# A change to a kernel

A Trainium2 kernel in Tile for eight cores. Each change is traced through the code before it is run; then its result is given, and at the end why.

## The inputs

From the reference program:

~~~python
kernel_name = 'mk_pixart_resid_d1_seqx_r8_bc4d80'
~~~

The reference program's inputs, by name, type and shape, before any split over the cores:

~~~text
x: bfloat16 [16, 128, 128]
ctx_1024: bfloat16 [16, 128, 128]
cond_1024: bfloat16 [16, 128]
L0_xcond_fusion_W: bfloat16 [128, 256]
L0_xcond_fusion_b: bfloat16 [128]
L0_xcond_ln_gamma: bfloat16 [128]
L0_xcond_ln_beta: bfloat16 [128]
L0_ffn_Wq: bfloat16 [128, 128]
L0_ffn_bq: bfloat16 [128]
L0_ffn_Wk: bfloat16 [128, 128]
L0_ffn_bk: bfloat16 [128]
L0_ffn_Wv: bfloat16 [128, 128]
L0_ffn_bv: bfloat16 [128]
L0_ffn_Wo: bfloat16 [128, 128]
L0_ffn_bo: bfloat16 [128]
L0_ffn_router_w: bfloat16 [128, 1]
L0_ffn_router_b: bfloat16 [1]
L0_ffn_W1: bfloat16 [4, 128, 512]
L0_ffn_b1: bfloat16 [4, 512]
L0_ffn_W2: bfloat16 [4, 512, 128]
L0_ffn_b2: bfloat16 [4, 128]
L0_ffn_ln1_g: bfloat16 [128]
L0_ffn_ln1_b: bfloat16 [128]
L0_ffn_ln2_g: bfloat16 [128]
L0_ffn_ln2_b: bfloat16 [128]
~~~

## The kernel

This version passes the check below.

~~~python
import numpy as np
import ml_dtypes
from concourse import mybir
ACT = mybir.ActivationFunctionType
OP = mybir.AluOpType
AX = mybir.AxisListType
BF = mybir.dt.bfloat16
F16 = mybir.dt.float16
F32 = mybir.dt.float32
I32 = mybir.dt.int32
P = 128
EPS = 1e-5
NB = 2
BIG = 1e30
_CORES = ("core_a", "core_b", "hbm")
def input_shard_spec():
    return {"x": (_CORES, None, None)}
R_COND, R_GAM, R_BET, R_FB, R_BV, R_BO, R_RW, R_G1, R_B1, R_B2 = 0, 4, 5, 6, 7, 8, 9, 10, 11, 12
NA, NBV = 6, 7
NV = NA + NBV
def _consts():
    eye = np.eye(P, dtype=np.float32)
    cen = eye - 1.0 / P
    return np.concatenate([eye, cen, -cen], 1).astype(np.float16)
def _consts2():
    t = np.zeros((P, 3 * P), np.float32)
    t[0, 0:P] = 1.0
    for c in range(2):
        t[c, P + c * P:P + (c + 1) * P] = 1.0
    return t.astype(np.float16)
def _masks():
    t = np.zeros((P, 4, P), np.float32)
    for e in range(4):
        t[e, e] = -BIG
    return t.reshape(P, 4 * P).astype(ml_dtypes.bfloat16)
def _chunksel():
    t = np.zeros((P, 4, P), np.float32)
    for c in range(4):
        t[32 + c, c] = 1.0
    return t.reshape(P, 4 * P).astype(ml_dtypes.bfloat16)
def _consts32():
    t = np.zeros((P, 8), np.float32)
    for p in range(P):
        t[p, (p % 64) // 16] = 1.0
    t[:4, 4] = [0, 1, 2, 3]
    return t
HOPS = {"PA": 197, "PD": 197, "DP": 176, "AP": 163, "AD": 152, "DA": 152, "DD": 127, "AA": 127, "AG": 61, "DG": 68,
        "GD": 70, "GA": 70, "GP": 110, "PP": 0, "GG": 60, "PG": 150}
class Sched:
    def __init__(self):
        self.free = {}
        self.events = {}
        self.units = {}
        self.fill = lambda gap: None
    def start(self, s, eng):
        return max(s[0] + (HOPS.get(s[4] + eng, 110) if s[4] else 0), self.free.get(eng, 0))
    def pick(self, s):
        y = s[1]
        if y[0] == "X":
            return min(((e, d) for e, d in y[1]), key=lambda o: self.start(s, o[0]) + o[1])
        return (y[1], y[2]) if y[0] == "F" else y
    def run(self, gens, starts, prio):
        live = []
        for i, g in enumerate(gens):
            s = [starts[i], None, g, prio[i], None]
            if self.advance(s, None):
                live.append(s)
        while live:
            moved = False
            for s in list(live):
                y = s[1]
                if y[0] == "W" and y[1] in self.events:
                    s[0], s[4] = max(s[0], self.events[y[1]]), None
                    moved = True
                    if not self.advance(s, None):
                        live.remove(s)
            if moved:
                continue
            for s in sorted(live, key=lambda s: s[0] + s[3]):
                if s[1][0] == "Q" and self.units[s[1][1]]:
                    u = min(self.units[s[1][1]])
                    self.units[s[1][1]].remove(u)
                    if u[0] > s[0]:
                        s[0], s[4] = u[0], None
                    moved = True
                    if not self.advance(s, u[1]):
                        live.remove(s)
                    break
            if moved:
                continue
            ready = [s for s in live if s[1][0] not in "WQ"]
            s = min(ready, key=lambda s: self.start(s, self.pick(s)[0]) + s[3])
            eng, dur = self.pick(s)
            st = self.start(s, eng)
            if eng == "P":
                self.fill(st - self.free.get(eng, 0))
            self.free[eng] = st + dur
            if s[1][0] != "F":
                s[0], s[4] = st + dur, eng
            if not self.advance(s, eng):
                live.remove(s)
            if eng == "P":
                self.fill(None)
    def advance(self, s, val):
        try:
            y = s[2].send(val)
            while y[0] in "SR":
                if y[0] == "S":
                    self.events[y[1]] = s[0] + 150
                else:
                    self.units[y[1]].append((s[0] + 150, y[2]))
                y = next(s[2])
            s[1] = y
            return True
        except StopIteration:
            return False
def kernel(tc, ins, outs):
    nc = tc.nc
    out = outs[0]
    V, S, PE, G = nc.vector, nc.scalar, nc.tensor, nc.gpsimd
    ctab = nc.inline_tensor(_consts(), "ctab")
    ctab2 = nc.inline_tensor(_consts2(), "ctab2")
    ctab32 = nc.inline_tensor(_consts32(), "ctab32")
    cmask = nc.inline_tensor(_masks(), "cmask")
    csel = nc.inline_tensor(_chunksel(), "csel")
    with tc.sbuf_pool(name="w", bufs=1) as wp, tc.sbuf_pool(name="t", bufs=2) as tp, tc.psum_pool(name="ps", bufs=1) as pp:
        def bank(i, name):
            return pp.tile([P, 512], F32, name=name, tag=f"k{i}", bufs=1)
        dz = wp.tile([P, 512], F16, name="dz")
        V.memset(dz[:], 0.0)
        warm = [bank(6, "warm0"), 0]
        def dummy(n):
            if warm[0] is not None:
                PE.matmul(warm[0][:, 0:n], lhsT=dz[:, 0:P], rhs=dz[:, 0:n], start=True, stop=True)
        def fill(gap):
            if gap is not None and gap > 120:
                for _ in range(min(int(gap * 0.45 / 56), 40)):
                    dummy(P)
        x_t = wp.tile([P, NB, P], BF, name="x_t")
        nc.sync.dma_start(out=x_t[:], in_=ins["x"].rearrange("b s h -> s b h"))
        cc = wp.tile([P, 3 * P], F16, name="cc")
        nc.scalar.dma_start(out=cc[:], in_=ctab[:])
        ident, cen, cneg = (cc[:, i * P:(i + 1) * P] for i in range(3))
        wctx = wp.tile([P, 4, P], BF, name="wctx")
        nc.sync.dma_start(out=wctx[:], in_=ins["ctx_1024"][0:4].rearrange("l h i -> h l i"))
        vA = wp.tile([NA, P], BF, name="vA")
        vB = wp.tile([NBV, P], BF, name="vB")
        def vload(eng, nm, t, r):
            src = ins[nm]
            src = src[:].unsqueeze(0) if len(src.shape) == 1 else src[:, :].rearrange("a b -> b a")
            eng.dma_start(out=t[r:r + 1, :], in_=src)
        nc.sync.dma_start(out=vA[0:4, :], in_=ins["cond_1024"][0:4, :])
        vload(nc.scalar, "L0_xcond_ln_gamma", vA, R_GAM)
        vload(nc.scalar, "L0_xcond_ln_beta", vA, R_BET)
        S.preload_act_table_set("sigmoid_and_others")
        for i, nm in enumerate(("L0_xcond_fusion_b", "L0_ffn_bv", "L0_ffn_bo", "L0_ffn_router_w", "L0_ffn_ln1_g", "L0_ffn_ln1_b", "L0_ffn_ln2_b")):
            if i >= 4:
                vload(nc.sync, nm, vB, i)
        cc2 = wp.tile([P, 3 * P], F16, name="cc2")
        nc.sync.dma_start(out=cc2[:], in_=ctab2[:])
        onesr, sel2 = cc2[:, 0:P], cc2[:, P:3 * P]
        fw = wp.tile([P, 2, P], BF, name="fw")
        nc.sync.dma_start(out=fw[:], in_=ins["L0_xcond_fusion_W"].rearrange("h (d i) -> h d i", d=2))
        wqkvo = wp.tile([P, 4, P], BF, name="wqkvo")
        for i, nm in ((3, "L0_ffn_Wo"), (0, "L0_ffn_Wq"), (1, "L0_ffn_Wk"), (2, "L0_ffn_Wv")):
            nc.sync.dma_start(out=wqkvo[:, i, :], in_=ins[nm][:, :])
        c32 = wp.tile([P, 8], F32, name="c32")
        nc.sync.dma_start(out=c32[:], in_=ctab32[:])
        qkb = wp.tile([P, 2, 8, 16], BF, name="qkb")
        V.memset(qkb[:], 0.0)
        V.memset(qkb[0:2, 1, :, 8:9], 1.0)
        nc.sync.dma_start(out=qkb[0:2, 0, :, 0:8], in_=ins["L0_ffn_bq"].rearrange("(g h d) -> g h d", g=2, h=8))
        nc.sync.dma_start(out=qkb[0:2, 1, :, 0:8], in_=ins["L0_ffn_bk"].rearrange("(g h d) -> g h d", g=2, h=8))
        rb = wp.tile([4, 1], BF, name="rb")
        nc.sync.dma_start(out=rb[:], in_=ins["L0_ffn_router_b"][:].unsqueeze(0).broadcast_to([4, 1]))
        b1m = wp.tile([P, 4, P], BF, name="b1m")
        nc.sync.dma_start(out=b1m[:].rearrange("p e f -> p (e f)"), in_=cmask[:])
        nc.sync.dma_start(out=b1m[32:36, :, :], in_=ins["L0_ffn_b1"].rearrange("e (c f) -> c e f", c=4))
        nmr = []
        for b in range(NB):
            t = wp.tile([P, 4, P], BF, name=f"nmr{b}")
            nc.sync.dma_start(out=t[:].rearrange("p e f -> p (e f)"), in_=csel[:])
            nmr.append(t)
        b2r = wp.tile([P, P], BF, name="b2r")
        G.memset(b2r[:], 0.0)
        nc.sync.dma_start(out=b2r[0:4, :], in_=ins["L0_ffn_b2"][:, :])
        g2b = wp.tile([P, P], BF, name="g2b")
        nc.sync.dma_start(out=g2b[:], in_=ins["L0_ffn_ln2_g"][:].unsqueeze(0).broadcast_to([P, P]))
        w1 = wp.tile([P, 4, 512], BF, name="w1")
        nc.sync.dma_start(out=w1[:], in_=ins["L0_ffn_W1"].rearrange("e i f -> i e f"))
        w2 = wp.tile([P, 4, 4, P], BF, name="w2")
        nc.sync.dma_start(out=w2[:], in_=ins["L0_ffn_W2"].rearrange("e (c f) h -> f e c h", c=4))
        mhalf = wp.tile([P, 2], F32, name="mhalf")
        G.memset(mhalf[:], -0.5)
        epsc = wp.tile([P, 1], F32, name="epsc")
        G.memset(epsc[:], EPS)
        msched = tc.manual_schedule(engines={mybir.EngineType.PE, mybir.EngineType.Activation, mybir.EngineType.DVE, mybir.EngineType.Pool})
        msched.__enter__()
        for _ in range(7):
            dummy(512)
        mvs = wp.tile([P, NB, 2], F32, name="mvs")
        vex = wp.tile([P, NB], F32, name="vex")
        rsx = wp.tile([P, NB], F32, name="rsx")
        xT = wp.tile([P, NB, P], F16, name="xT")
        xhT = wp.tile([P, NB, P], F16, name="xhT")
        wT = wp.tile([P, 4, P], BF, name="wT")
        vc = wp.tile([P, NV], F32, name="vc")
        vcb = wp.tile([P, NV], BF, name="vcb")
        nub = wp.tile([P, 4], F32, name="nub")
        gam = vc[:, R_GAM:R_GAM + 1]
        betb = vcb[:, R_BET:R_BET + 1]
        wg = wp.tile([P, 3, P], F16, name="wg")
        cg = wp.tile([P, P], F16, name="cg")
        ub = wp.tile([P, 4], F32, name="ub")
        cbr = wp.tile([P, P], F16, name="cbr")
        V.memset(cbr[:], 0.0)
        pw = bank(7, "pw")
        def xln(b):
            st = tp.tile([P, 6], F32, name=f"stx{b}")
            yield "D", 202
            V.bn_stats(out=st[:], in_=x_t[:, b, :])
            yield "D", 75
            V.bn_aggr(out=mvs[:, b, :], in_=st[:])
            yield "D", 69
            V.tensor_scalar(out=vex[:, b:b + 1], in0=mvs[:, b, 1:2], scalar1=EPS, scalar2=None, op0=OP.add)
            yield "G", 505
            G.tensor_tensor(out=rsx[:, b:b + 1], in0=vex[:, b:b + 1], in1=mhalf[:, 0:1], op=OP.pow)
            yield "S", f"xpow{b}"
            xh = tp.tile([P, P], F16, name=f"xh{b}")
            yield "D", 223
            V.tensor_scalar(out=xh[:], in0=x_t[:, b, :], scalar1=mvs[:, b, 0:1], scalar2=rsx[:, b:b + 1], op0=OP.subtract, op1=OP.mult)
            pt = bank(2 * b, f"pt{b}")
            yield "P", 110
            PE.matmul(pt[:, 0:P], lhsT=xh[:], rhs=ident, start=True, stop=True)
            yield "D", 198
            V.tensor_copy(out=xhT[:, b, :], in_=pt[:, 0:P])
            yield from layer0(b)
            yield "S", f"gates{b}"
        def prep_w0():
            yield "P", 440
            for l in range(4):
                PE.matmul(pw[:, l * P:(l + 1) * P], lhsT=wctx[:, l, :], rhs=ident, start=True, stop=True)
            yield "A", 158
            S.copy(out=wT[:, 0, :], in_=pw[:, 0:P])
            pv = bank(5, "pv")
            yield "P", 30
            PE.matmul(pv[:, 0:NA], lhsT=vA[:], rhs=ident[0:NA, 0:NA], start=True, stop=True)
            yield "D", 75
            V.tensor_copy(out=vc[:, 0:NA], in_=pv[:, 0:NA])
            yield "D", 69
            V.tensor_scalar(out=nub[:, 0:1], in0=vc[:, 0:1], scalar1=-1.0, scalar2=None, op0=OP.mult)
            yield "D", 69
            V.tensor_copy(out=vcb[:, 0:NA], in_=vc[:, 0:NA])
            yield from prep_gru()
        def prep_dma():
            yield "W", "xpow1"
            for i, nm in enumerate(("L0_xcond_fusion_b", "L0_ffn_bv", "L0_ffn_bo", "L0_ffn_router_w")):
                yield "G", 510
                vload(nc.gpsimd, nm, vB, i)
        def prep_vb():
            pv = bank(7, "pv2")
            yield "P", 30
            PE.matmul(pv[:, 0:NBV], lhsT=vB[:], rhs=ident[0:NBV, 0:NBV], start=True, stop=True)
            yield "D", 75
            V.tensor_copy(out=vc[:, NA:NV], in_=pv[:, 0:NBV])
            yield "D", 69
            V.tensor_copy(out=vcb[:, NA:NV], in_=vc[:, NA:NV])
        def prep_gru():
            yield "A", 300
            S.copy(out=wT[:, 1:4, :], in_=pw[:, P:4 * P].rearrange("p (l h) -> p l h", l=3))
            yield "D", 160
            V.tensor_scalar(out=cg[:], in0=cen, scalar1=gam, scalar2=None, op0=OP.mult)
            yield "D", 230
            V.tensor_scalar(out=wg[:], in0=wT[:, 1:4, :], scalar1=gam, scalar2=None, op0=OP.mult)
            pb = bank(7, "pb")
            yield "P", 120
            for l in range(1, 4):
                PE.matmul(pb[:, l:l + 1], lhsT=wT[:, l, :], rhs=betb, start=True, stop=True)
            PE.matmul(pb[0:1, P:2 * P], lhsT=betb, rhs=cen, start=True, stop=True)
            yield "D", 70
            V.tensor_tensor(out=ub[:, 1:4], in0=pb[:, 1:4], in1=vc[:, 1:4], op=OP.add)
            yield "D", 70
            V.tensor_scalar(out=nub[:, 1:4], in0=ub[:, 1:4], scalar1=-1.0, scalar2=None, op0=OP.mult)
            yield "D", 200
            V.tensor_copy(out=cbr[0:1, :], in_=pb[0:1, P:2 * P])
            yield "S", "wgru"
        bankB = {}
        hcrF = {}
        def gates(b, d, l, pu, i):
            a = tp.tile([P, P], F32, name=f"a{b}{d}", tag=f"a{b}{d}")
            ac = tp.tile([P, P], F32, name=f"ac{b}{d}", tag=f"ac{b}{d}")
            th = tp.tile([P, P], F32, name=f"th{b}{d}", tag=f"th{b}{d}")
            nb_ = tp.tile([P, P], F32, name=f"nb{b}{d}", tag=f"nb{b}{d}")
            yield "A", 251
            S.activation(out=a[:], in_=pu, func=ACT.Sigmoid, bias=nub[:, l:l + 1], scale=-1.0)
            yield "F", "D", 135
            V.tensor_scalar(out=ac[:], in0=a[:], scalar1=1e-8, scalar2=None, op0=OP.max)
            yield "A", 251
            S.activation(out=th[:], in_=pu, func=ACT.Tanh, bias=ub[:, l:l + 1] if l else vc[:, 0:1], scale=1.0)
            yield "R", "u", i
            yield "D", 202
            V.scalar_tensor_tensor(out=nb_[:], in0=a[:], scalar=1.0, in1=th[:], op0=OP.subtract, op1=OP.mult)
            return ac, nb_
        def after(b, d, l, ac, nb_, hprev):
            g = 2 * b + d
            h = tp.tile([P, P], F16, name=f"h{b}{d}", tag=f"h{b}{d}")
            rv = slice(None, None, -1) if d else slice(None)
            pB = bankB[g]
            ft, tk = pB[:, 2 * P:3 * P], pB[:, 0:P]
            if l > 0:
                yield "F", "P", 240
                PE.matmul(ft, lhsT=cg[:], rhs=hprev[:], start=True, stop=False)
                PE.matmul(ft, lhsT=cbr[:], rhs=onesr, start=False, stop=False)
                PE.matmul(tk, lhsT=hprev[:], rhs=cg[:], start=False, stop=False)
                PE.matmul(tk, lhsT=onesr, rhs=cbr[:], start=False, stop=False)
            yield "D", 316
            V.tensor_tensor_scan(out=h[:, rv], data0=ac[:, rv], data1=nb_[:, rv], initial=0.0, op0=OP.mult, op1=OP.add)
            yield "P", 120
            PE.matmul(ft, lhsT=cneg, rhs=h[:], start=(l == 0), stop=False)
            PE.matmul(tk, lhsT=h[:], rhs=cneg, start=False, stop=True)
            jk = tp.tile([P, P + 1], BF, name=f"jk{b}{d}", tag=f"jk{b}{d}")
            ve = tp.tile([P, 1], F32, name=f"ve{b}{d}", tag=f"ve{b}{d}")
            r = tp.tile([P, 1], F16, name=f"r{b}{d}", tag=f"r{b}{d}")
            hs = tp.tile([P, P], F32, name=f"hs{b}{d}", tag=f"hs{b}{d}")
            yield "A", 251
            S.activation(out=jk[:], in_=pB[:, 0:P + 1], func=ACT.Square, scale=P ** -0.5, accum_out=ve[:])
            yield "F", "A", 158
            S.copy(out=hs[:], in_=ft)
            yield "G", 505
            G.tensor_tensor(out=r[:], in0=ve[:], in1=mhalf[:, 0:1], op=OP.pow)
            i = yield "Q", "u"
            yield "P", 60
            pu = bank(i, f"pr{b}{d}{l}")
            PE.matmul(pu[:, 0:P], lhsT=r[:, 0:1].broadcast_to([P, P]), rhs=ident, start=True, stop=True)
            hn = tp.tile([P, P], F16, name=f"hcr{b}{d}", tag=f"hcr{b}{d}")
            yield "D", 202
            V.tensor_tensor(out=hn[:], in0=pu[:, 0:P], in1=hs[:], op=OP.mult)
            if l == 3:
                yield "R", "u", i
                return hn
            yield "P", 60
            PE.matmul(pu[:, P:2 * P], lhsT=wg[:, l, :], rhs=hn[:], start=True, stop=True)
            return hn, pu[:, P:2 * P], i
        shared0 = {}
        def layer0(b):
            i = yield "Q", "u"
            yield "P", 60
            pu = bank(i, f"pu0{b}")
            PE.matmul(pu[:, 0:P], lhsT=wT[:, 0, :], rhs=xhT[:, b, :], start=True, stop=True)
            shared0[b] = yield from gates(b, 0, 0, pu[:, 0:P], i)
        def stream(b, d):
            g = 2 * b + d
            yield "W", f"gates{b}"
            yield "W", "wgru"
            if g not in bankB:
                bankB[g] = bank(g, f"pB{g}")
                V.memset(bankB[g][:, P:P + 1], float(np.sqrt(P * EPS)))
            hn, pu, i = yield from after(b, d, 0, *shared0[b], None)
            for l in range(1, 4):
                ac, nb_ = yield from gates(b, d, l, pu, i)
                if l == 3:
                    yield "S", f"tanh{g}"
                    hn = yield from after(b, d, l, ac, nb_, hn)
                else:
                    hn, pu, i = yield from after(b, d, l, ac, nb_, hn)
            hcrF[g] = hn
            yield "S", f"h{g}"
        fT = wp.tile([P, 2, P], BF, name="fT")
        fgt = wp.tile([P, 2, P], F16, name="fgt")
        fgc = wp.tile([P, 2, P], F16, name="fgc")
        fcol = wp.tile([P, 1], F16, name="fcol")
        woT = wp.tile([P, P], BF, name="woT")
        woc = wp.tile([P, P], F16, name="woc")
        rows = wp.tile([P, 3, P], F16, name="rows")
        G.memset(rows[:], 0.0)
        wpad = wp.tile([P, 2, 16, 16], BF, name="wpad")
        rb32 = wp.tile([4, 1], F32, name="rb32")
        nmx, va, mks = [], [], []
        for b in range(NB):
            mks.append(wp.tile([P, P], BF, name=f"mk{b}"))
            G.memset(mks[b][:], 0.0)
            nmx.append(wp.tile([P, 2, 8, 16], BF, name=f"nmx{b}"))
            va.append(wp.tile([P, 16, 9], BF, name=f"va{b}"))
        def prep_late():
            pf = bank(7, "pf")
            yield "P", 352
            for d in range(2):
                PE.matmul(pf[:, d * P:(d + 1) * P], lhsT=fw[:, d, :], rhs=ident, start=True, stop=True)
                PE.matmul(pf[:, (2 + d) * P:(3 + d) * P], lhsT=fw[:, d, :], rhs=cen, start=True, stop=True)
            yield "A", 264
            S.copy(out=fT[:], in_=pf[:, 0:2 * P].rearrange("p (d h) -> p d h", d=2))
            yield "A", 358
            S.activation(out=fgc[:], in_=pf[:, 2 * P:4 * P].rearrange("p (d h) -> p d h", d=2), func=ACT.Copy, scale=gam)
            yield "D", 200
            V.tensor_scalar(out=fgt[:], in0=fT[:], scalar1=gam, scalar2=None, op0=OP.mult)
            pf2 = bank(7, "pf2")
            yield "P", 110
            PE.matmul(pf2[:, 0:P], lhsT=wqkvo[:, 3, :], rhs=ident, start=True, stop=True)
            for d in range(2):
                PE.matmul(pf2[:, P:P + 1], lhsT=fT[:, d, :], rhs=betb, start=(d == 0), stop=(d == 1))
            yield "D", 70
            V.tensor_tensor(out=fcol[:], in0=pf2[:, P:P + 1], in1=vc[:, R_FB:R_FB + 1], op=OP.add)
            yield "A", 158
            S.copy(out=woT[:], in_=pf2[:, 0:P])
            pr = bank(7, "pr")
            yield "P", 60
            PE.matmul(pr[:, 0:P], lhsT=woT[:], rhs=cen, start=True, stop=True)
            yield "A", 158
            S.copy(out=woc[:], in_=pr[:, 0:P])
            yield "P", 385
            PE.matmul(pr[0:1, P:2 * P], lhsT=fcol[:], rhs=cen, start=True, stop=True)
            PE.matmul(pr[0:1, 2 * P:3 * P], lhsT=fcol[:], rhs=ident, start=True, stop=False)
            PE.matmul(pr[0:1, 2 * P:3 * P], lhsT=vcb[:, R_B2:R_B2 + 1], rhs=ident, start=False, stop=True)
            PE.matmul(pr[0:1, 3 * P:4 * P], lhsT=vcb[:, R_BO:R_BO + 1], rhs=cen, start=True, stop=False)
            PE.matmul(pr[0:1, 3 * P:4 * P], lhsT=vcb[:, R_BV:R_BV + 1], rhs=woc[:], start=False, stop=True)
            yield "A", 400
            S.copy(out=rows[0:1].rearrange("p c h -> p (c h)"), in_=pr[0:1, P:4 * P])
            yield "S", "late"
        def prep_pool():
            yield "G", 500
            G.memset(wpad[:], 0.0)
            for i in range(2):
                yield "G", 230
                G.tensor_copy(out=wpad[:, i, :, 0:8], in_=wqkvo[:, i, :].rearrange("p (h d) -> p h d", d=8))
            for b in range(NB):
                yield "G", 300
                G.memset(nmx[b][:], 0.0)
                G.memset(va[b][:, :, 8:9], 1.0)
            yield "G", 100
            G.tensor_copy(out=rb32[:], in_=rb[:])
        def xtrans(b):
            pt = bank(7, f"ptx{b}")
            yield "P", 60
            PE.matmul(pt[:, 0:P], lhsT=x_t[:, b, :], rhs=ident, start=True, stop=True)
            yield "A", 158
            S.copy(out=xT[:, b, :], in_=pt[:, 0:P])
        def chain(*gens):
            for g in gens:
                yield from g
        def exp_table():
            for g in range(4):
                yield "W", f"tanh{g}"
            yield "A", 1283
            S.preload_act_table_set("natural_log_exp_and_others")
            yield "S", "table"
        qps, kps, kms, qp2s, srcTs, x1bs, pos, p1s, x3s, hTs, pk2s = ({} for _ in range(11))
        ys = [wp.tile([P, P], BF, name=f"y{b}") for b in range(NB)]
        every = [wp.tile([P, 8, P], BF, name=f"every{b}") for b in range(NB)]
        sc = 8 ** -0.5
        def rsq(b, nm, var):
            l = tp.tile([P, 1], F32, name=f"l{nm}{b}")
            r = tp.tile([P, 1], F32, name=f"r{nm}{b}")
            yield "A", 188
            S.activation(out=l[:], in_=var, func=ACT.Ln, bias=epsc[:], scale=1.0)
            yield "A", 94
            S.activation(out=r[:], in_=l[:], func=ACT.Exp, scale=-0.5)
            return r
        def fuse(b):
            yield "W", "late"
            yield "W", f"h{2 * b}"
            yield "W", f"h{2 * b + 1}"
            h0, h1 = hcrF[2 * b], hcrF[2 * b + 1]
            p2 = bankB[2 * b]
            yield "P", 230
            PE.matmul(p2[:, 0:P], lhsT=xT[:, b, :], rhs=cen, start=True, stop=False)
            PE.matmul(p2[:, 0:P], lhsT=onesr, rhs=rows[:, 0, :], start=False, stop=False)
            PE.matmul(p2[:, 0:P], lhsT=h0[:], rhs=fgc[:, 0, :], start=False, stop=False)
            PE.matmul(p2[:, 0:P], lhsT=h1[:], rhs=fgc[:, 1, :], start=False, stop=True)
            jk = tp.tile([P, P + 1], BF, name=f"jkf{b}")
            ve = tp.tile([P, 1], F32, name=f"vef{b}")
            rf = tp.tile([P, 1], F32, name=f"rf{b}")
            s16 = tp.tile([P, P], F16, name=f"s16{b}")
            yield "A", 251
            S.activation(out=jk[:], in_=p2[:, 0:P + 1], func=ACT.Square, scale=P ** -0.5, accum_out=ve[:])
            yield "G", 505
            G.tensor_tensor(out=rf[:], in0=ve[:], in1=mhalf[:, 0:1], op=OP.pow)
            yield "D", 258
            V.tensor_scalar(out=s16[:], in0=p2[:, 0:P], scalar1=rf[:], scalar2=None, op0=OP.mult)
            yield "P", 60
            PE.matmul(p2[:, 2 * P:3 * P], lhsT=s16[:], rhs=ident, start=True, stop=True)
            srcT = tp.tile([P, P], F16, name=f"srcT{b}")
            yield "D", 198
            V.tensor_copy(out=srcT[:], in_=p2[:, 2 * P:3 * P])
            srcTs[b] = srcT
            yield "S", f"srcT{b}"
            i = yield "Q", "s"
            yield "P", 230
            pk2 = bank(i, f"pk2{b}")
            project(pk2, 1, srcT)
            pk2s[b] = pk2[:, 0:2 * P].rearrange("p (g s) -> p g s", g=2)
            kms[b] = tp.tile([P, 4, 2, P], BF, name=f"km{b}")
            yield "S", f"pk2{b}"
            for h in range(2):
                yield "D", 392
                V.tensor_scalar(out=kms[b][:, h], in0=pk2s[b], scalar1=c32[:, h:h + 1], scalar2=None, op0=OP.mult)
            yield "S", f"kmD{b}"
            yield "W", f"kmA{b}"
            yield "R", "s", i
        def project(pj, i, srcT):
            PE.matmul(pj[:, 0:2 * P], lhsT=qkb[:, i].rearrange("p h d -> p (h d)"), rhs=sel2, start=True, stop=False)
            for g in range(2):
                PE.matmul(pj[:, g * P:(g + 1) * P], lhsT=wpad[:, i, 8 * g:8 * g + 8, :].rearrange("p h d -> p (h d)"),
                          rhs=srcT[:], start=False, stop=(g == 1))
        def masks(b):
            yield "W", f"pk2{b}"
            for h in range(2, 4):
                yield "A", 350
                S.activation(out=kms[b][:, h], in_=pk2s[b], func=ACT.Copy, scale=c32[:, h:h + 1])
            yield "S", f"kmA{b}"
        def queries(b):
            yield "W", f"srcT{b}"
            i = yield "Q", "s"
            yield "P", 230
            pq = bank(i, f"pq{b}")
            project(pq, 0, srcTs[b])
            qps[b] = tp.tile([P, 2, P], BF, name=f"qp{b}")
            qp2s[b] = tp.tile([P, 2, P], BF, name=f"qq{b}")
            yield "A", 264
            S.copy(out=qps[b][:].rearrange("p g s -> p (g s)"), in_=pq[:, 0:2 * P])
            yield "S", f"qp{b}"
            yield "R", "s", i
        def values(b):
            yield "W", f"qp{b}"
            h0, h1 = hcrF[2 * b], hcrF[2 * b + 1]
            i = yield "Q", "s"
            yield "P", 300
            p1 = bank(i, f"p1{b}")
            PE.matmul(p1[:, P:2 * P], lhsT=srcTs[b][:], rhs=wqkvo[:, 2, :], start=True, stop=True)
            PE.matmul(p1[:, 0:P], lhsT=xT[:, b, :], rhs=ident, start=True, stop=False)
            PE.matmul(p1[:, 0:P], lhsT=onesr, rhs=rows[:, 1, :], start=False, stop=False)
            PE.matmul(p1[:, 0:P], lhsT=h0[:], rhs=fgt[:, 0, :], start=False, stop=False)
            PE.matmul(p1[:, 0:P], lhsT=h1[:], rhs=fgt[:, 1, :], start=False, stop=True)
            x1bs[b] = tp.tile([P, P], F32, name=f"x1b{b}")
            yield "A", 158
            S.copy(out=va[b][:, :, 0:8], in_=p1[:, P:2 * P].rearrange("p (h d) -> p h d", d=8))
            yield "S", f"va{b}"
            yield "A", 158
            S.copy(out=x1bs[b][:], in_=p1[:, 0:P])
            yield "S", f"x1b{b}"
            yield "R", "s", i
        def attend(b, g):
            yield "W", f"qp{b}"
            yield "W", f"kmD{b}"
            yield "W", f"kmA{b}"
            qp, km, qp2 = qps[b], kms[b], qp2s[b]
            ii = []
            for hf in range(2):
                i = yield "Q", "s"
                ii.append(i)
            yield "P", 300
            s1 = [bank(ii[hf], f"s1{b}{g}{hf}") for hf in range(2)]
            for hf in range(2):
                sl = slice(64 * hf, 64 * hf + 64)
                PE.matmul(s1[hf][:], lhsT=qp[sl, g, :], rhs=km[sl, :, g, :], start=True, stop=True)
            for hf in range(2):
                yield "D", 600
                V.tensor_reduce(out=nmx[b][:, g, 4 * hf:4 * hf + 4, 8], in_=s1[hf][:].rearrange("p (h k) -> p h k", k=P), axis=AX.X, op=OP.max, negate=True)
                yield "R", "s", ii[hf]
            i = yield "Q", "s"
            yield "P", 60
            ptm = bank(i, f"ptm{b}{g}")
            PE.matmul(ptm[:, 0:P], lhsT=nmx[b][:, g].rearrange("p h d -> p (h d)"), rhs=ident, start=True, stop=True)
            yield "D", 202
            V.tensor_tensor(out=qp2[:, g, :], in0=ptm[:, 0:P], in1=qp[:, g, :], op=OP.add)
            yield "R", "s", i
            yield "W", f"va{b}"
            yield "W", "table"
            ii = []
            for hf in range(2):
                i = yield "Q", "s"
                ii.append(i)
            yield "P", 300
            s2 = [bank(ii[hf], f"s2{b}{g}{hf}") for hf in range(2)]
            for h in range(4):
                for hf in range(2):
                    sl = slice(64 * hf, 64 * hf + 64)
                    PE.matmul(s2[hf][:, h * P:(h + 1) * P], lhsT=km[sl, h, g, :], rhs=qp2[sl, g, :], start=True, stop=True)
            for hf in range(2):
                pr = tp.tile([P, 512], F16, name=f"pr{b}{hf}")
                yield "A", 480
                S.activation(out=pr[:], in_=s2[hf][:], func=ACT.Exp, scale=sc)
                yield "R", "s", ii[hf]
                yield ("F" if hf == 0 else "P"), *(("P", 150) if hf == 0 else (150,))
                if b not in pos:
                    pos[b] = bank(2 * b, f"po{b}")
                    V.memset(pos[b][:, 3 * P:3 * P + 1], float(np.sqrt(P * EPS)))
                po = pos[b]
                for h in range(4):
                    hh = 8 * g + 4 * hf + h
                    PE.matmul(po[:, hh * 9:hh * 9 + 9], lhsT=pr[:, h * P:(h + 1) * P], rhs=va[b][:, hh, :], start=True, stop=True)
            yield "S", f"pv{b}{g}"
        def attn_out(b):
            yield "W", f"pv{b}0"
            yield "W", f"pv{b}1"
            yield "W", f"x1b{b}"
            p3 = pos[b]
            po3 = pos[b][:, 0:144].rearrange("p (h d) -> p h d", d=9)
            ri = tp.tile([P, 16, 1], F32, name=f"ri{b}")
            yield "D", 165
            V.reciprocal(out=ri[:], in_=po3[:, :, 8:9])
            at = tp.tile([P, P], F16, name=f"at{b}")
            yield "D", 202
            V.tensor_tensor(out=at[:].rearrange("p (h d) -> p h d", d=8), in0=po3[:, :, 0:8], in1=ri[:].broadcast_to([P, 16, 8]), op=OP.mult)
            yield "P", 60
            PE.matmul(p3[:, P:2 * P], lhsT=at[:], rhs=ident, start=True, stop=True)
            aT = tp.tile([P, P], F16, name=f"aT{b}")
            eng = yield "X", (("A", 158), ("D", 198))
            (S.copy if eng == "A" else V.tensor_copy)(out=aT[:], in_=p3[:, P:2 * P])
            yield "P", 180
            PE.matmul(p3[:, 2 * P:3 * P], lhsT=srcTs[b][:], rhs=ident, start=True, stop=False)
            PE.matmul(p3[:, 2 * P:3 * P], lhsT=onesr, rhs=rows[:, 2, :], start=False, stop=False)
            PE.matmul(p3[:, 2 * P:3 * P], lhsT=aT[:], rhs=woc[:], start=False, stop=True)
            jk = tp.tile([P, P + 1], BF, name=f"jg{b}")
            ve = tp.tile([P, 1], F32, name=f"vg{b}")
            r = tp.tile([P, 1], F32, name=f"rg{b}")
            yield "A", 251
            S.activation(out=jk[:], in_=p3[:, 2 * P:3 * P + 1], func=ACT.Square, scale=P ** -0.5, accum_out=ve[:])
            yield "G", 505
            G.tensor_tensor(out=r[:], in0=ve[:], in1=mhalf[:, 0:1], op=OP.pow)
            t16 = tp.tile([P, P], F16, name=f"t16{b}")
            yield "D", 258
            V.tensor_scalar(out=t16[:], in0=p3[:, 2 * P:3 * P], scalar1=r[:], scalar2=None, op0=OP.mult)
            yield "P", 60
            PE.matmul(p3[:, P:2 * P], lhsT=t16[:], rhs=ident, start=True, stop=True)
            x3 = tp.tile([P, P], F16, name=f"x3{b}")
            x3s[b] = x3
            yield "D", 319
            V.tensor_scalar(out=x3[:], in0=p3[:, P:2 * P], scalar1=vc[:, R_G1:R_G1 + 1], scalar2=vc[:, R_B1:R_B1 + 1], op0=OP.mult, op1=OP.add)
            yield "P", 60
            PE.matmul(p3[0:4, 0:P], lhsT=vcb[:, R_RW:R_RW + 1].broadcast_to([P, 4]), rhs=x3[:], start=True, stop=True)
            hTs[b] = tp.tile([P, 4, 4, P], BF, name=f"hT{b}")
            yield "S", f"x3{b}"
            pkk = p3[0:4, 0:P]
            ki = tp.tile([4, P], I32, name=f"ki{b}")
            yield "D", 258
            V.tensor_scalar(out=ki[:], in0=pkk, scalar1=rb32[:], scalar2=None, op0=OP.add)
            gt = tp.tile([4, P], F32, name=f"gt{b}")
            yield "D", 263
            V.scalar_tensor_tensor(out=gt[:], in0=pkk, scalar=rb32[:], in1=ki[:], op0=OP.add, op1=OP.is_lt)
            kf = tp.tile([4, P], I32, name=f"kf{b}")
            yield "D", 202
            V.tensor_tensor(out=kf[:], in0=ki[:], in1=gt[:], op=OP.subtract)
            ke = tp.tile([4, P], I32, name=f"ke{b}")
            yield "D", 135
            V.tensor_scalar(out=ke[:], in0=kf[:], scalar1=3, scalar2=None, op0=OP.bitwise_and)
            yield "D", 396
            V.tensor_scalar(out=nmr[b][0:4], in0=ke[:].unsqueeze(1).broadcast_to([4, 4, P]), scalar1=c32[0:4, 4:5], scalar2=None, op0=OP.not_equal)
            yield "S", f"nm{b}"
            yield "G", 257
            G.tensor_scalar(out=mks[b][0:4, :], in0=nmr[b][0:4, 0, :], scalar1=-1.0, scalar2=1.0, op0=OP.mult, op1=OP.add)
            yield "S", f"mk{b}"
        def expert(b, e):
            yield "W", f"x3{b}"
            if e > 0:
                yield "W", f"nm{b}"
            i = yield "Q", "s"
            yield "P", 225
            pe_ = bank(i, f"pe{b}{e}")
            for c in range(4):
                PE.matmul(pe_[:, c * P:(c + 1) * P], lhsT=w1[:, e, c * P:(c + 1) * P], rhs=x3s[b][:], start=(c == 0), stop=False)
            yield "W", f"nm{b}"
            yield "P", 215
            PE.matmul(pe_[:], lhsT=b1m[:, e, :], rhs=nmr[b][:].rearrange("p c s -> p (c s)"), start=False, stop=True)
            o = hTs[b][:, e].rearrange("p c s -> p (c s)")
            eng = yield "X", (("A", 478), ("D", 598))
            if eng == "A":
                S.activation(out=o, in_=pe_[:], func=ACT.Relu)
            else:
                V.tensor_scalar(out=o, in0=pe_[:], scalar1=0.0, scalar2=None, op0=OP.max)
            yield "R", "s", i
            yield "S", f"hT{b}{e}"
        def combine(b):
            yield "W", f"mk{b}"
            yield "P", 110
            pz = pos[b][:, 2 * P:3 * P]
            PE.matmul(pz, lhsT=mks[b][:], rhs=b2r[:], start=True, stop=False)
            PE.matmul(pz, lhsT=x3s[b][:], rhs=ident, start=False, stop=False)
            for e in range(4):
                yield "W", f"hT{b}{e}"
                yield "P", 225
                for c in range(4):
                    PE.matmul(pz, lhsT=hTs[b][:, e, c, :], rhs=w2[:, e, c, :], start=False, stop=(e == 3 and c == 3))
            st = tp.tile([P, 6], F32, name=f"st{b}")
            mv = tp.tile([P, 2], F32, name=f"mv{b}")
            yield "D", 198
            V.bn_stats(out=st[:], in_=pz)
            yield "D", 75
            V.bn_aggr(out=mv[:], in_=st[:])
            z1 = tp.tile([P, P], F32, name=f"z1{b}")
            yield "F", "D", 263
            V.scalar_tensor_tensor(out=z1[:], in0=pz, scalar=mv[:, 0:1], in1=g2b[:], op0=OP.subtract, op1=OP.mult)
            rs = yield from rsq(b, "z", mv[:, 1:2])
            yield "D", 263
            V.scalar_tensor_tensor(out=ys[b][:], in0=z1[:], scalar=rs[:], in1=x1bs[b][:], op0=OP.mult, op1=OP.add)
            yield "G", 1500
            with tc.collective(replica_groups=[list(range(8))], shared_outs=[every[b][:]], sems=1) as c:
                (recv,) = c.sems
                inc = c.remote_dma_broadcast_einops(every[b][:], ys[b][:], remote_sem=recv, repeat="R p f -> S p R f")
                c.wait_inc(recv, inc, acquire=[every[b][:]])
            nc.sync.dma_start(out=out.rearrange("(r b) s h -> b s r h", b=NB)[b], in_=every[b][:])
        sched = Sched()
        sched.fill = fill
        sched.units = {"u": [(0, 4), (0, 5)], "s": []}
        def lend(*events, units=(), us=0, to="s"):
            for e in events:
                yield "W", e
            for _ in range(us):
                i = yield "Q", "u"
                units = units + (i,)
            for i in units:
                yield "R", to, i
        gens = [(xln(0), 0, 0), (xln(1), 0, 50), (prep_w0(), 800, 100), (stream(0, 0), 0, 0), (stream(0, 1), 0, 0), (stream(1, 0), 0, 0), (stream(1, 1), 0, 0),
                (chain(xtrans(0), xtrans(1), prep_vb(), prep_late()), 4500, 100), (prep_pool(), 4500, 300), (prep_dma(), 0, 300),
                (lend("late", units=(7,), to="u"), 0, 0), (lend("h1", units=(1,)), 0, 0), (lend("h3", units=(3,)), 0, 0), (lend("h0", "h1", us=1), 0, 0), (lend("h2", "h3", us=2), 0, 0), (exp_table(), 0, 400)]
        for b in range(NB):
            pb = 0
            gens += [(fuse(b), 0, pb), (masks(b), 0, pb), (queries(b), 0, pb), (values(b), 0, pb + 30), (attend(b, 0), 0, pb), (attend(b, 1), 0, pb + 20),
                     (attn_out(b), 0, pb - 200)] + [(expert(b, e), 0, pb + 5 * e) for e in range(4)] + [(combine(b), 0, pb - 100)]
        sched.run(*zip(*gens))
        msched.__exit__(None, None, None)
~~~

## The check

Each version is built for the chip and then run in the instruction-level simulator with its race detector on. The run must end, and the outputs must be finite and agree with the reference within bounds. A version can fail by a data race, a semaphore race, a deadlock, NaN or inf, wrong values, a read of memory that it has not written, or a refusal by the build. The simulator fills memory that was never written with NaN and refuses most reads of bytes that still belong to an earlier tile. Tile gives a tile its slot at its first write; tiles of one tag take their slots in the order in which the code first writes them, while other ready work may be reordered; a deadlock over slots is found when the kernel is built.

## Change 1, to the kernel above

~~~diff
--- before.py
+++ after.py
@@ -46,12 +46,13 @@
     return t
 HOPS = {"PA": 197, "PD": 197, "DP": 176, "AP": 163, "AD": 152, "DA": 152, "DD": 127, "AA": 127, "AG": 61, "DG": 68,
         "GD": 70, "GA": 70, "GP": 110, "PP": 0, "GG": 60, "PG": 150}
+SLOG=[]
 class Sched:
     def __init__(self):
         self.free = {}
         self.events = {}
         self.units = {}
-        self.fill = lambda gap: None
+        self.fill = lambda gap, st: None
     def start(self, s, eng):
         return max(s[0] + (HOPS.get(s[4] + eng, 110) if s[4] else 0), self.free.get(eng, 0))
     def pick(self, s):
@@ -93,14 +94,15 @@
             eng, dur = self.pick(s)
             st = self.start(s, eng)
             if eng == "P":
-                self.fill(st - self.free.get(eng, 0))
+                self.fill(st - self.free.get(eng, 0), st)
+            SLOG.append((eng, st, dur, s[2].__name__+str(s[2].gi_frame.f_locals.get('b',''))))
             self.free[eng] = st + dur
             if s[1][0] != "F":
                 s[0], s[4] = st + dur, eng
             if not self.advance(s, eng):
                 live.remove(s)
             if eng == "P":
-                self.fill(None)
+                self.fill(None, 0)
     def advance(self, s, val):
         try:
             y = s[2].send(val)
@@ -132,8 +134,8 @@
         def dummy(n):
             if warm[0] is not None:
                 PE.matmul(warm[0][:, 0:n], lhsT=dz[:, 0:P], rhs=dz[:, 0:n], start=True, stop=True)
-        def fill(gap):
-            if gap is not None and gap > 120:
+        def fill(gap, st):
+            if gap is not None and gap > 120 and st > 5000:
                 for _ in range(min(int(gap * 0.45 / 56), 40)):
                     dummy(P)
         x_t = wp.tile([P, NB, P], BF, name="x_t")
@@ -338,6 +340,8 @@
             if l == 3:
                 yield "R", "u", i
                 return hn
+            if l == 0:
+                yield "W", "wgru"
             yield "P", 60
             PE.matmul(pu[:, P:2 * P], lhsT=wg[:, l, :], rhs=hn[:], start=True, stop=True)
             return hn, pu[:, P:2 * P], i
@@ -351,7 +355,6 @@
         def stream(b, d):
             g = 2 * b + d
             yield "W", f"gates{b}"
-            yield "W", "wgru"
             if g not in bankB:
                 bankB[g] = bank(g, f"pB{g}")
                 V.memset(bankB[g][:, P:P + 1], float(np.sqrt(P * EPS)))
@@ -709,8 +712,8 @@
                 units = units + (i,)
             for i in units:
                 yield "R", to, i
-        gens = [(xln(0), 0, 0), (xln(1), 0, 50), (prep_w0(), 800, 100), (stream(0, 0), 0, 0), (stream(0, 1), 0, 0), (stream(1, 0), 0, 0), (stream(1, 1), 0, 0),
-                (chain(xtrans(0), xtrans(1), prep_vb(), prep_late()), 4500, 100), (prep_pool(), 4500, 300), (prep_dma(), 0, 300),
+        gens = [(xln(0), 0, 0), (xln(1), 0, 50), (prep_w0(), 1150, 100), (stream(0, 0), 0, 0), (stream(0, 1), 0, 0), (stream(1, 0), 0, 0), (stream(1, 1), 0, 0),
+                (chain(xtrans(0), xtrans(1), prep_vb(), prep_late()), 4500, 400), (prep_pool(), 4500, 300), (prep_dma(), 0, 300),
                 (lend("late", units=(7,), to="u"), 0, 0), (lend("h1", units=(1,)), 0, 0), (lend("h3", units=(3,)), 0, 0), (lend("h0", "h1", us=1), 0, 0), (lend("h2", "h3", us=2), 0, 0), (exp_table(), 0, 400)]
         for b in range(NB):
             pb = 0
~~~

### Trace

1. Hunks in order.
   - `SLOG=[]` and `SLOG.append(...)` keep Python bookkeeping only.
   - `fill` gains `st`, and its warm-up dummies on bank 6 are emitted only for `st > 5000`.
   - `after` gains `if l == 0: yield "W", "wgru"` before the `wg` matmul into `pu[:, P:2 * P]` (banks 4 and 5).
   - `stream` loses its `wgru` wait.
   - `prep_w0` starts at 1150 instead of 800. It writes `pw` (bank 7), `pv` (bank 5), `wT`, `vc`, `nub` and `vcb`.
   - The `chain(...)` priority goes from 100 to 400.

2. Logging. `s[2].gi_frame.f_locals` is read before `advance`, while the generator is suspended, so the frame exists. Every tuple in `gens` holds a generator, `chain` and `lend` included. The value never reaches an instruction, so this closes.

3. Fill. Both call sites pass two arguments: `self.fill(st - ..., st)` and `self.fill(None, 0)`. The new `fill` takes two, and `None` is tested first. Fewer dummies on bank 6 leave no reader without data, because nothing reads `warm0`.

4. Moved `wgru` wait: who needs what `prep_gru` makes? `cg` and `cbr` are read in `after` only under `if l > 0`, and layer 0 precedes that in each stream. `wg[:, l, :]` is read after the new wait when l is 0. `ub` with l of 1 or more is read in `gates` after it. Layer 0 itself uses `cneg`, `h`, `mhalf` and `ident`. Could unit holding deadlock? At most two streams hold 4 and 5 while waiting for `wgru`; `prep_gru` asks for no unit (`pb = bank(7, "pb")`). Closed.

5. Banks 0 to 3 for `bankB`. Stream (0,0) takes bank 0 after `gates0`; `pt0`'s reader, the `xhT` copy, is emitted earlier in `xln(0)`. Bank 2 is alike for b = 1.

6. Start time 1150. `layer0` and `gates` have no event on `prep_w0`: only the simulated clock puts `wT[:, 0, :]`, `nub[:, 0:1]` and `vc[:, 0:1]` ahead of their readers. Is that order kept? `Sched.run` chooses the smallest `start + prio`, and code is emitted in that order, so the clock has to be run by hand.

7. Opening trips.
   - xln0 D 0–202; xln1 D 202–404 (key 252 against 329).
   - xln0 aggr 404–479; xln1 aggr 531–606 (key 581 against 606); xln0 add 606–675.
   - xln0 G starts at 675+68=743 and ends at 1248; xln1 add 733–802.
   - prep P has key 1250 and runs 1150–1590: the four `pw` matmuls.
   - xln1 G (key 1298) 1248–1753; xln0 `xh` starts at 1318 and ends at 1541.
   - xln0 P starts at 1541+176=1717 and ends at 1827.

8. Middle trips.
   - xln1 `xh` (key 1873) 1823–2046.
   - prep A (key 1887) starts at 1590+197=1787 and ends at 1945: `wT[:, 0, :]` is written.
   - xln0 `xhT` copy: max(2024, 2046)=2046, ends at 2244. It then takes unit 4; its P start is 2244+176=2420.
   - prep_dma G (key 2203) 1903–2413.
   - prep P (key 2208) starts at 1945+163=2108 and ends at 2138: `pv`.
   - xln1 P (key 2272) 2222–2332.
   - xln0 P (key 2420) 2420–2480: `pu00` reads `wT[:, 0, :]`, already written at the A step. That reader is safe.

9. Deciding trips, with D free at 2244.
   - Ready keys: prep D 75 at 2138+197=2335, key 2435; xln1 D 198 at 2332+197=2529, key 2579; xln0 A 251 at 2480+197=2677, key 2677; prep_dma key 2773.
   - prep D 75 goes first, 2335–2410: `V.tensor_copy(out=vc[:, 0:NA], ...)`. So `vc[:, 0:1]` is written.
   - prep's next step is D 69, the `nub[:, 0:1]` write: 2410+127=2537, key 2637.
   - xln1 has key 2579, which is smaller, so its `xhT` copy takes D for 2529–2727.
   - prep's D 69 now starts at 2727, key 2827.
   - xln0's A step has key 2677, below 2773 and 2827, so it is picked next.
   - It emits `S.activation(out=a[:], in_=pu, func=ACT.Sigmoid, bias=nub[:, l:l + 1], scale=-1.0)` with l = 0.
   - `V.tensor_scalar(out=nub[:, 0:1], ...)` has not been emitted yet.

10. Does anything else write `nub[:, 0:1]` earlier? `nub` is `wp.tile([P, 4], F32, name="nub")` with no memset. Its only other write is `nub[:, 1:4]` in `prep_gru`, later still. The sigmoid is therefore the first access of that tile, and it is a read. Tile's dependency tracking follows the traced order, so the later write becomes a write after a read and cannot supply the bias; the Trainium skill's ScalarE page has the bias enter the affine `x'` itself, so the read is genuine. Could the margin be an arithmetic slip? The two deciding gaps are 2579 against 2637 and 2677 against 2827, both clear.

11. Check of the method against start 800. Then prep P runs 800–1240, A 1437–1595, P 30 near 1758, D 75 from about 1985 (key near 2085, behind at most one xln D step). D 69 follows well before 2677. The old start thus gives the order that the passing code needs, and the 350 shift removes it.

12. Remaining places. Bank 5: `pv` is read at 2335, before `pu01` is emitted (P start 2727+176=2903), so its bytes are safe. Chain priority 400 delays `late`, whose readers wait on it by event. `prep_vb` produces `vc[:, R_FB]`, read in the same chain, and `R_RW`, `R_G1`, `R_B1`, read in `attn_out` behind `x1b` and the attention steps; `fuse` waits on `late`, so these follow.

13. Weighing. The bias read of `nub[:, 0:1]` ahead of any write is fixed by a deterministic Python order, so it holds on every run and comes very early. No race is formed, since tracked order still exists between the read and the later write. NaN reaching the outputs would be a later consequence of the same read. The forecast is a read of memory that was never written.

Verdict before the run: it reads memory that it has not written, or goes out of bounds (chance of passing: 5 in 100).

### Result

The version read memory that it had not written, or went out of bounds.

~~~text
concourse.bass_interp.WorkerFailure: Worker process crashed during simulation: 1 (exit code 1), 2 (exit code 1), 3 (exit code 1), 4 (exit code 1), 5 (exit code 1), 6 (exit code 1), 7 (exit code 1), 8 (exit code 1)
Worker 1 raised RuntimeError: Attempt to read data for sbuf tensor nub_176 (id: 35) accessed memory that's uninitialized
(The other workers' errors are in this exception's `raised`, and on stderr.)
~~~

## Trying a fix

Steps 9 and 10 found it: the uninitialized `nub_176` of worker 1's message is `nub`, whose column 0 the first sigmoid reads before its write. Layer 0 needs an event from `prep_w0`. `xtrans` orders bank 7 against `pb` by clock alone, so it waits for `wgru`.

~~~diff
--- before.py
+++ after.py
@@ -252,4 +252,5 @@
             yield "D", 69
             V.tensor_scalar(out=nub[:, 0:1], in0=vc[:, 0:1], scalar1=-1.0, scalar2=None, op0=OP.mult)
+            yield "S", "w0"
             yield "D", 69
             V.tensor_copy(out=vcb[:, 0:NA], in_=vc[:, 0:NA])
@@ -348,4 +349,5 @@
         shared0 = {}
         def layer0(b):
+            yield "W", "w0"
             i = yield "Q", "u"
             yield "P", 60
@@ -433,4 +435,5 @@
             G.tensor_copy(out=rb32[:], in_=rb[:])
         def xtrans(b):
+            yield "W", "wgru"
             pt = bank(7, f"ptx{b}")
             yield "P", 60
~~~

The event follows the writes of `wT[:, 0, :]`, `vc` and `nub[:, 0:1]`, so layer 0 cannot read them early, and `pv` leaves bank 5 first. `prep_w0` takes no unit, so neither wait closes a cycle. The chain now starts after the last read of `pb`. The remaining risk is the shifted clock, which still alone orders `prep_dma` before `prep_vb` and `prep_pool` before its readers; both have wide margins by hand count. Chance of passing: 84 in 100.

The patched version passed the check.

The pass confirms the `w0` event, which cures the fault; the patched version was not run on a chip. Layer 0 gives up overlap with the first part of `prep_w0`. The `wgru` wait in `xtrans` adds order that no run tested alone or showed to be needed, and lets the chain be emitted only after `prep_gru`. "both have wide margins by hand count" is unsupported: no count is printed. `prep_vb` could wait on an event from `prep_dma`.

## Why change 1 failed

The deciding rule, write traced before read, comes from the code and the message. Start 800 protected the bias only by the modelled clock: the write had start 2446 and key 2546, ahead of 2579 for the `xhT` copy of `xln(1)`. A chip (not run) would be harmed: the Trainium skill's ScalarE page has the bias enter the affine, so stale bytes would shift the gate.

The trace in hindsight. The forecast was right, by the real cause. Step 9 decided it; its keys 2579 against 2637 and 2677 against 2827 recount exactly, as do those of steps 7 and 8.

Step 11 has false numbers. "P 30 near 1758": bank 5's transpose waits for P to be free and runs 1827–1857. "D 75 from about 1985 (key near 2085, behind at most one xln D step)": its data allows 2054, but the `xhT` copy of `xln(0)` holds D to 2244, so that copy to `vc` runs 2244–2319. The `nub` write follows at 2446–2515, and the step's conclusion stands, by 33 over the copy of `xln(1)`.

The message confirms step 10. Step 13 named no second fault, and the patched version showed none.

To carry over. When a start time or priority changes in a kernel whose emission order comes from a modelled clock, list each tile read whose write is placed ahead of it neither by an event nor by the order within one generator, and rerun the keys by hand to see that its write is still emitted first.
